# A change to a kernel

A Trainium2 kernel in raw Bass. Each change is traced through the code before it is run; then its result is given, and at the end why.

## The reference

~~~python
import numpy as np
import jax
import jax.numpy as jnp
def _softmax(x, axis=-1):
    return jax.nn.softmax(x, axis=axis)
def _gelu(x):
    return jax.nn.gelu(x, approximate=True)
def _silu(x):
    return jax.nn.silu(x)
def _sigmoid(x):
    return jax.nn.sigmoid(x)
def _layernorm(x, axis=-1, eps=1e-05):
    m = jnp.mean(x, axis=axis, keepdims=True)
    v = jnp.var(x, axis=axis, keepdims=True)
    return (x - m) / jnp.sqrt(v + eps)
def _scatter_add(tgt, idx, src, axis=0):
    return tgt.at[idx].add(src)
def _segment_sum(src, seg, n):
    return jax.ops.segment_sum(src, seg, n)
kernel_name = 'mk_adj_preln_d1_adj_r2_42ec4a'
def setup_inputs(seed: int=0):
    np.random.seed(seed)
    _w = jnp.asarray
    def _rec_inputs():
        import jax
        import jax.numpy as jnp
        _gk = jax.random.key(seed)
        x = -0.001003 + 1 * jax.random.normal(jax.random.fold_in(_gk, 1), (6144, 128), jnp.float32)
        _a = jax.random.bernoulli(jax.random.fold_in(_gk, 2), 0.000651042, (6144, 6144))
        adj = _a.astype(jnp.int32)
        return (x, adj)
    x, adj = _rec_inputs()
    def _L0_gnn_setup():
        import jax, jax.numpy as jnp
        import numpy as np
        M = 6144
        N = 6144
        D = 128
        TEMPERATURE = 0.07
        NEG_PAD = jnp.float32(-2 ** 32 + 1)
        key = jax.random.key(seed)
        k1, k2, k3, k4 = jax.random.split(key, 4)
        xx_anchor = jax.random.normal(k1, (M, D), dtype=jnp.float32)
        inp = jax.random.normal(k2, (N, D), dtype=jnp.float32)
        adj = (jax.random.uniform(k3, (M, N)) < 0.002).astype(jnp.int32)
        limit = jnp.sqrt(6.0 / (D + D)).astype(jnp.float32)
        weight = jax.random.uniform(k4, (D, D), minval=-limit, maxval=limit, dtype=jnp.float32)
        return {'xx_anchor': xx_anchor, 'input': inp, 'adj': adj, 'weight': weight}
    _L0_gnn_all = _L0_gnn_setup()
    _L0_gnn_in = {k: v for k, v in _L0_gnn_all.items() if k in ('input', 'weight')}
    del _L0_gnn_all
    return {'x': x, 'adj': adj, 'L0_gnn_input': _L0_gnn_in['input'], 'L0_gnn_weight': _L0_gnn_in['weight']}
def reference(x, adj, L0_gnn_input, L0_gnn_weight):
    import jax
    import jax.numpy as jnp
    def _L0_gnn_ref(xx_anchor, input, adj, weight):
        import jax, jax.numpy as jnp
        import numpy as np
        M = 6144
        N = 6144
        D = 128
        TEMPERATURE = 0.07
        NEG_PAD = jnp.float32(-2 ** 32 + 1)
        anchor_adj = jnp.einsum('md,de,ne->mn', xx_anchor, weight, input)
        scores = jnp.where(adj > 0, anchor_adj, NEG_PAD)
        atten = jax.nn.softmax(scores / TEMPERATURE, axis=1)
        return atten @ input
    h = jnp.maximum(_layernorm(x, axis=-1), 0.0)
    x = x + _L0_gnn_ref(h, L0_gnn_input, adj, L0_gnn_weight)
    return x
_drawn_inputs = setup_inputs
def setup_inputs(seed=0):
    import zlib
    import numpy as np
    out = dict(_drawn_inputs(seed))
    spreads = {}
    factors = {}
    for name, (base, spread) in spreads.items():
        noise = np.random.default_rng([zlib.crc32(name.encode()), seed]).standard_normal(out[name].shape)
        drawn = base * np.exp(spread * noise) if base else spread * noise
        out[name] = jnp.asarray(drawn.astype(out[name].dtype))
    for name, factor in factors.items():
        out[name] = (out[name] * factor).astype(out[name].dtype)
    return out
~~~

## The kernel

This version passes the check below. Parts that the changes do not touch are left out, as marked.

~~~python
import concourse.bass as bass
from concourse import mybir
from contextlib import ExitStack
def gnn_masked_attention_kernel(
    nc: bass.Bass,
    x: bass.AP,
    adj: bass.AP,
    nodes: bass.AP,
    weight: bass.AP,
    out: bass.AP,
):
    fp32 = mybir.dt.float32
    fp16 = mybir.dt.float16
    int32 = mybir.dt.int32
    uint32 = mybir.dt.uint32
# ... lines 16 to 18 left out
    M, D = x.shape
    N = nodes.shape[0]
    P = 128
    TILES = M // P
    BLOCKS = N // P
    TURN = 512
    TURNS = N // TURN
    PER_TURN = TURN // P
    SCORE = 1024
    SCORES = N // SCORE
    CONV = 2048
    CONVS = N // CONV
    PER_CONV = CONV // SCORE
# ... lines 32 to 34 left out
    PARTS = 4
    PART = BLOCKS // PARTS
    PART_TURNS = TURNS // PARTS
# ... lines 38 to 44 left out
    PRESENT_STEP = -2.0 ** 40
    ABSENT = 2.0 ** 39
    TEMPERATURE = 0.07
# ... lines 48 to 70 stand in the diff
    out_v = out.rearrange("(t p) d -> t p d", p=P)
    nodes_v = nodes.rearrange("(j b p) d -> j p b d", p=P, b=NODE_PART)
    ctx = ExitStack()
    with ctx:
        def sb(name, shape, dt):
            return ctx.enter_context(nc.sbuf_tensor(name, shape, dt))
        def pb(name, shape, dt):
            return ctx.enter_context(nc.psum_tensor(name, shape, dt))
        def sem(name):
            return ctx.enter_context(nc.semaphore(name))
        yT_hi = sb("yT_hi", [P, N], fp16)
# ... lines 82 to 94 stand in the diff
        h_split = sb("h_split", [P, 2, 2, D], fp16)
        x_ln = sb("x_ln", [P, 2, D], fp32)
        x_res = sb("x_res", [P, 2, D], fp32)
        fin_a = sb("fin_a", [P, 2, D], fp32)
        fin = sb("fin", [P, 2, D], fp32)
        ident = sb("ident", [P, P], fp32)
# ... lines 101 to 107 left out
        neg_max = sb("neg_max", [P, 2, 1], fp32)
        chunk_sum = sb("chunk_sum", [P, 2, SUMS], fp32)
# ... lines 110 to 119 left out
        scale = scale_bits[:, :].bitcast(fp32)
# ... lines 121 to 124 left out
        y_field = sb("y_field", [P, 1], int32)
        y_down = sb("y_down", [P, 1], int32)
        y_scale_bits = sb("y_scale_bits", [P, 1], int32)
        y_unscale_bits = sb("y_unscale_bits", [P, 1], int32)
        y_scale = y_scale_bits[:, :].bitcast(fp32)
# ... lines 130 to 140 stand in the diff
        nodes_bank = [ps_s[i][:, TURN:2 * TURN] for i in range(2)]
        y_bank = ps_t + [ps_o]
        Y_BANKS = BANKS + 1
        top_areas = [ps_t[2][:, 0:P], ps_o[:, 0:P]]
        w_in = sem("w_in")
# ... lines 146 to 152 stand in the diff
        half_done = sem("half_done")
        coded = sem("coded")
# ... lines 155 to 183 left out
        split_freed = sem("split_freed")
# ... lines 185 to 189 left out
        v_lo_pool_done = sem("v_lo_pool_done")
        scores_made = sem("scores_made")
        masked = sem("masked")
# ... lines 193 to 200 stand in the diff
        hi_e_done = sem("hi_e_done")
        lo_e_done = sem("lo_e_done")
        sp_waited = sem("sp_waited")
        hi_done = sem("hi_done")
        pv_done = sem("pv_done")
# ... lines 206 to 211 left out
        dve_waited = sem("dve_waited")
        def loads(u, s):
# ... lines 214 to 315 stand in the diff
                    sp.sem_inc(sp_waited, 1)
                    sp.dma_start_transpose(hT[:, nxt, :, :], h_split[:, nxt, :, :].rearrange("p s n -> p (s n)"))\
# ... lines 318 to 326 stand in the diff
            steps(sp, step)
        @block.gpsimd
        def _(pool):
            nc.gpsimd.memset(ident[:, :], 0.0).then_inc(ident_zero, 1)
            nc.gpsimd.memset(minus_half[:, :], -0.5).then_inc(half_done, 1)
            pool.wait_ge(ident_zero, 1)
            nc.gpsimd.affine_select(out=ident[:, :], in_=ident[:, :], compare_op=ALU.not_equal, fill=1.0,
                                    base=0, pattern=[[-1, P]], channel_multiplier=1).then_inc(ident_done, 1)
            pool.wait_ge(half_done, 1)
            def make_h(u, s):
                pool.wait_ge(aggr_done, u + 1)
                pool.sem_inc(pool_waited, 1)
                nc.gpsimd.tensor_scalar(var_eps[:, s, :], mean_var[:, s, 1:2], EPS, H_SCALE ** -2, ALU.add, ALU.mult)\
                    .then_inc(var_done, 1)
                pool.wait_ge(var_done, u + 1)
                nc.gpsimd.tensor_tensor(rstd[:, s, :], var_eps[:, s, :], minus_half[:, :], ALU.pow)\
                    .then_inc(rstd_done, 1)
                pool.wait_ge(rstd_done, u + 1)
                pool.sem_inc(pool_waited, 1)
                nc.gpsimd.tensor_scalar(h_centred[:, s, :], x_ln[:, s, :], mean_var[:, s, 0:1], 0.0,
                                        ALU.subtract, ALU.max).then_inc(h_centred_done, 1)
                pool.wait_ge(h_centred_done, u + 1)
                if isinstance(u, int) and 2 <= u < 2 + H_TENSOR:
                    pool.wait_ge(h_turned, u - 1)
                pool.sem_inc(pool_waited, 1)
                nc.gpsimd.tensor_scalar(h[:, s, :], h_centred[:, s, :], rstd[:, s, :], 1.0, ALU.mult, ALU.mult)\
                    .then_inc(h_done, 1)
            def split_h(u, s):
                pool.wait_ge(h_done, u + 1)
                if not (isinstance(u, int) and u < 2 + H_TENSOR):
                    pool.wait_ge(hT_in[s], h_turns(u - 2, s))
                pool.sem_inc(pool_waited, 1)
                nc.gpsimd.tensor_scalar(h_split[:, s, 0, :], h[:, s, :], 1.0, 1.0, ALU.mult, ALU.mult)\
                    .then_inc(h_hi_done, 1)
# ... lines 361 to 370 stand in the diff
                pool.wait_ge(scale_steps, 4)
                pool.wait_ge(v_hi_done, i + 1)
                nc.gpsimd.tensor_scalar(nodes_raw[:, blocks, :], nodes_raw[:, blocks, :], scale, 1.0,
                                        ALU.mult, ALU.mult).then_inc(v_scaled, 1)
# ... lines 375 to 411 stand in the diff
                act.wait_ge(h_turned, u + 1)
# ... lines 413 to 452 stand in the diff
                    act.wait_ge(scale_steps, 4)
                blocks = slice(i * PART, (i + 1) * PART)
                nc.scalar.activation(v[:, blocks, 0, :], nodes_raw[:, blocks, :], ACT.Copy, scale=scale)\
# ... lines 456 to 464 stand in the diff
                nc.scalar.activation(yT_hi[:, k * TURN:(k + 1) * TURN], y_bank[k % Y_BANKS][:, :], ACT.Copy,
                                     scale=y_scale).then_inc(y_hi_done, 1)
            for u in range(2):
                act.dma_start(x_ln[:, u, :], x_v[u]).then_inc(x_ln_in[u], 16)
            for k in range(TURNS):
                act.wait_ge(nodes_turned, k + 1)
                nc.scalar.activation(nodesT[:, k * TURN:(k + 1) * TURN], nodes_bank[k % 2], ACT.Copy)\
# ... lines 472 to 475 left out
                if k == TURNS - 2:
                    y_hi(0)
            for k in range(TURNS):
                if k > 0:
# ... lines 480 to 518 stand in the diff
            act.dma_start(out_v[TILES - 1], fin[:, last, :]).then_inc(stored[last], 16)
            for s in range(2):
                act.wait_ge(stored[s], 16 * (TILES // 2))
        @block.vector
        def _(dve):
            def x_stats(u, s):
                dve.wait_ge(x_ln_in[s], loads(u, s))
                nc.vector.bn_stats(stats[:, s, :], x_ln[:, s, :]).then_inc(stats_done, 1)
                dve.wait_ge(stats_done, u + 1)
                dve.sem_inc(dve_waited, 1)
                nc.vector.bn_aggr(mean_var[:, s, :], stats[:, s, :]).then_inc(aggr_done, 1)
            def lo_h(u, s, area):
# ... lines 531 to 547 stand in the diff
                dve.wait_ge(masked, u * SCORES + SCORES)
                nc.vector.tensor_reduce(row_max[:, s, :], chunk_max[:, s, :], AX.X, ALU.max).then_inc(max_done, 1)
                dve.wait_ge(max_done, u + 1)
# ... lines 551 to 577 stand in the diff
                dve.wait_ge(recip_done, u + 1)
                nc.vector.tensor_scalar(inv_sum[:, s, :], recip[:, s, :], unscale, None, ALU.mult)\
                    .then_inc(inv_done, 1)
            def finish(u, s, free):
                dve.wait_ge(inv_done, u + 1)
                dve.wait_ge(x_res_in[s], loads(u, s))
                dve.wait_ge(pv_done, u * TURNS + TURNS)
                nc.vector.scalar_tensor_tensor(out=fin_a[:, s, :], in0=ps_o[:, 0:D], scalar=inv_sum[:, s, :],
                                               in1=x_res[:, s, :], op0=ALU.mult, op1=ALU.add)\
                    .then_inc(fin_a_done, 1)
                dve.wait_ge(fin_a_done, u + 1)
                if free:
                    dve.wait_ge(stored[s], loads(u - 2, s))
# ... lines 591 to 599 left out
            def y_scales():
# ... lines 601 to 608 left out
                nc.vector.tensor_scalar(y_down[:, :], y_field[:, :], float(LEAST_Y_FIELD << 23),
                                        float((2 * 127 + Y_TOP) << 23), ALU.max, ALU.subtract).then_inc(y_steps, 1)
                dve.wait_ge(y_steps, 2)
                nc.vector.tensor_scalar(y_scale_bits[:, :], y_down[:, :], -1.0, None, ALU.mult).then_inc(y_steps, 1)
                nc.vector.tensor_scalar(y_unscale_bits[:, :], y_field[:, :], float(LEAST_Y_FIELD << 23),
                                        float(Y_TOP << 23), ALU.max, ALU.subtract).then_inc(y_steps, 1)
# ... lines 615 to 617 left out
            def nodes_scale():
# ... lines 619 to 624 left out
                nc.vector.tensor_scalar(unscale_bits[:, :], field[:, :], float(LEAST_FIELD << 23),
                                        float(NODES_TOP << 23), ALU.max, ALU.subtract).then_inc(scale_steps, 1)
# ... lines 627 to 641 left out
            nc.vector.tensor_copy(wT, ps_o[:, 0:D]).then_inc(wT_done, 1)
# ... lines 643 to 656 left out
            for u in range(2):
                lo_h(u, u, ps_s[u])
            for k in range(TURNS):
                y_lo(k)
                if k == 1:
                    nodes_scale()
# ... lines 663 to 717 stand in the diff
        def _(pe):
            def turn_h(u, s, area):
                pe.wait_ge(h_done, u + 1)
                nc.tensor.transpose(area[:, 0:P], h[:, s, :], ident[:, :]).then_inc(h_turned, 1)
            def score(s, j, i):
                part, y, q = ((0, yT_hi, 0), (0, yT_lo, 0), (0, yT_hi, 1), (0, yT_lo, 1),
                              (1, yT_hi, 0), (1, yT_hi, 1))[i]
                cols = slice(j * SCORE + q * 512, j * SCORE + (q + 1) * 512)
                made = nc.tensor.matmul(ps_s[j % 2][:, q * 512:(q + 1) * 512], hT[:, s, part, :], y[:, cols],
                                        start=(part == 0 and y is yT_hi), stop=(part == 1))
                if i == 5:
                    made.then_inc(scores_made, 1)
# ... lines 730 to 748 stand in the diff
                    pe.wait_ge(v_lo_pool_done, k // PART_TURNS + 1)
                for b in range(PER_TURN):
                    blk = k * PER_TURN + b
                    nc.tensor.matmul(ps_o[:, 0:2 * D], hi[b], v[:, blk, :, :].rearrange("p s d -> p (s d)"),
                                     start=(order == 0 and b == 0), stop=(order == TURNS - 1 and b == PER_TURN - 1),
                                     skip_group_check=True)
                    made = nc.tensor.matmul(ps_o[:, 0:D], lo[b], v[:, blk, 0, :],
# ... lines 756 to 769 stand in the diff
                multiply(E_FIRST + m, hi, lo, E_FIRST + m, at)
            pe.wait_ge(ident_done, 1)
            pe.wait_ge(w_in, 16)
            nc.tensor.transpose(ps_o[:, 0:D], w, ident[:, :]).then_inc(w_turned, 1)
            pe.wait_ge(w_spread, 1)
            nc.tensor.transpose(top_areas[0], spread_w, ident[:, :]).then_inc(w_sums_turned, 1)
# ... lines 776 to 783 left out
            for k in range(TURNS):
# ... lines 785 to 797 left out
                if k == TURNS - 3:
                    pe.wait_ge(nodes_spread, 1)
                    nc.tensor.transpose(top_areas[1], spread_nodes, ident[:, :]).then_inc(nodes_tops_turned, 1)
# ... lines 801 to 804 left out
            def first_scores(j):
                if j == 0:
                    pe.wait_ge(hT_lo_done, 2)
                    pe.wait_ge(nodesT_done, TURNS)
                pe.wait_ge(y_lo_done, 2 * (j + 1))
                scores_ready(0, j)
                for i in range(6):
                    score(0, j, i)
            for k in range(Y_BANKS, TURNS):
                make_y(k)
                if k % 2 == 1:
# ... lines 816 to 852 stand in the diff
    import concourse.bacc as _bacc
# ... lines 854 to 866 left out
~~~

## The check

Each version is built for the chip and then run in the instruction-level simulator with its race detector on. The run must end, and the outputs must be finite and agree with the reference within bounds. A version can fail by a data race, a semaphore race, a deadlock, NaN or inf, wrong values, a read of memory that it has not written, or a refusal by the build. The simulator fills memory that was never written with NaN and refuses most reads of bytes that still belong to an earlier tile.

## Change 1, to the kernel above

~~~diff
--- before.py
+++ after.py
@@ -48,23 +48,23 @@
     LOWEST = -3.0e38
     BANKS = 3
     SLOTS = 6
-    D_TURNS = 3
-    P_TURNS = 3
-    E_TURNS = 6
-    E_FIRST = D_TURNS + P_TURNS
+    P_TURNS = 4
+    E_TURNS = TURNS - P_TURNS
+    E_FIRST = P_TURNS
     E_COLS = E_TURNS * TURN
     E_PART = 2
     E_PARTS = E_TURNS // E_PART
     QUAD = 32
     QUADS = P // QUAD
-    S_AT = ((1, 5), (2, 0), (2, 1), (2, 2), (2, 3), (2, 4))
-    D_BANK = (2, 1, 2)
-    P_BANK = (0, 1, 0)
-    E_SUMS = 2
-    SUMS = D_TURNS + 1 + E_SUMS
+    P_BANK = (0, 1, 2, 0)
+    E_SUMS = E_PARTS
+    SUMS = 1 + E_SUMS
+    EARLY_E = 4
+    PROBS = 3
     H_TENSOR = 3
     HEAD = 3
-    TAIL = 5
+    TAIL = 9
+    UNROLL = 6
     LAST = TILES - 1
     adj_v = adj.rearrange("(t p) n -> t p n", p=P)
     x_v = x.rearrange("(t p) d -> t p d", p=P)
@@ -82,13 +82,12 @@
         yT_lo = sb("yT_lo", [P, N], fp16)
         v = sb("v", [P, BLOCKS, 2, D], fp16)
         nodes_raw = sb("nodes_raw", [P, BLOCKS, D], fp32)
-        probs = sb("probs", [P, 2, N], fp32)
-        adj_i = sb("adj_i", [P, 2, CONVS, CONV], int32)
+        probs = sb("probs", [P, PROBS, N], fp32)
+        adj_i = sb("adj_i", [P, CONVS, CONV], int32)
         pT_hi = sb("pT_hi", [P, BANKS, TURN], fp16)
         pT_lo = sb("pT_lo", [P, BANKS, TURN], fp16)
-        split = sb("split", [P, D_TURNS, 2, TURN], fp16)
-        pT_dma = sb("pT_dma", [P, D_TURNS, 2 * PER_TURN, P], fp16)
         squares_own = sb("squares_own", [P, QUADS, E_TURNS * PER_TURN, QUAD], fp32)
+        pT_e_hi = sb("pT_e_hi", [P, E_COLS], fp16)
         hT = sb("hT", [P, 2, 2, P], fp16)
         h_centred = sb("h_centred", [P, 2, D], fp32)
         h = sb("h", [P, 2, D], fp32)
@@ -130,11 +129,11 @@
         y_unscale = y_unscale_bits[:, :].bitcast(fp32)
         exp_scale = sb("exp_scale", [P, 1], fp32)
         nodesT = probs[:, 1, :]
-        w, wT, spread_w, spread_nodes = [pT_dma[:, 0, 2 * i:2 * i + 2, :].rearrange("q b d -> q (b d)").bitcast(fp32)
-                                         for i in range(4)]
-        freed = nodes_raw[:, 0:2 * PART, :].rearrange("q b d -> q (b d)")
-        squares = [squares_own, freed.rearrange("q (b k i) -> q b k i", b=QUADS, i=QUAD)]
-        pT_e = [nodes_raw[:, i * PART:(i + 1) * PART, :].rearrange("q b d -> q (b d)").bitcast(fp16) for i in range(2, PARTS)]
+        w, wT, spread_w, spread_nodes = [squares_own[:, i, 0:PER_TURN, :].rearrange("q k i -> q (k i)") for i in range(QUADS)]
+        freed = nodes_raw[:, :, :].rearrange("q b d -> q (b d)")
+        squares = [squares_own, freed[:, 0:E_COLS].rearrange("q (b k i) -> q b k i", b=QUADS, i=QUAD)]
+        pT_e = [pT_e_hi[:, :], freed[:, E_COLS:E_COLS + E_COLS // 2].bitcast(fp16)]
+        V_SQUARES = -(-E_COLS // (PART * D))
         ps_s = [pb(f"ps_s{i}", [P, SCORE], fp32) for i in range(2)]
         ps_t = [pb(f"ps_t{i}", [P, TURN], fp32) for i in range(BANKS)]
         ps_o = pb("ps_o", [P, 512], fp32)
@@ -146,7 +145,8 @@
         nodes_in = [sem(f"nodes_in{i}") for i in range(NODE_PARTS)]
         x_ln_in = [sem(f"x_ln_in{i}") for i in range(2)]
         x_res_in = [sem(f"x_res_in{i}") for i in range(2)]
-        adj_in = [[sem(f"adj_in{i}_{c}") for c in range(CONVS)] for i in range(2)]
+        adj_in = [sem(f"adj_in{c}") for c in range(CONVS)]
+        adj_first_in = [sem(f"adj_first_in{c}") for c in range(CONVS)]
         stored = [sem(f"stored{i}") for i in range(2)]
         ident_zero = sem("ident_zero")
         ident_done = sem("ident_done")
@@ -193,8 +193,6 @@
         max_done = sem("max_done")
         neg_max_done = sem("neg_max_done")
         exp_done = sem("exp_done")
-        exp_d_done = sem("exp_d_done")
-        turned_in = [sem(f"turned_in{i}") for i in range(D_TURNS)]
         exp_e_done = sem("exp_e_done")
         squared = sem("squared")
         exchanged = [sem(f"exchanged{i}") for i in range(2)]
@@ -214,102 +212,79 @@
             return u * 8 + (16 - 8 * s)
         def h_turns(u, s):
             return u * 8 + (8 * s - 16)
-        def split_d_count(t, q):
-            return t * (D_TURNS + P_TURNS) + (q + 1)
-        def split_p_count(t, q):
-            return t * (D_TURNS + P_TURNS) + (D_TURNS + 1 + q)
-        def hi_d_count(t, q):
-            if q == 0 and not (isinstance(t, int) and t == 0):
-                return t * (D_TURNS + P_TURNS)
-            return t * (D_TURNS + P_TURNS) + (q + 1)
-        def hi_p_count(t, q):
-            return t * (D_TURNS + P_TURNS) + (D_TURNS + 1, D_TURNS + 2, D_TURNS + (3 if isinstance(t, int) and t == LAST else 4))[q]
+        def split_count(t, q):
+            return t * P_TURNS + (q + 1)
         def columns(turn, turns=1):
             return slice(turn * TURN, (turn + turns) * TURN)
-        def exchanged_part(s, first, turns):
-            part = probs[:, s, columns(E_FIRST, E_TURNS)].rearrange("q (a k i) -> q a k i", a=QUADS, i=QUAD)
-            return part[:, :, first * PER_TURN:(first + turns) * PER_TURN, :]
+        def exchanged_part(r, c):
+            return probs[:, r, columns(E_FIRST + E_PART * c, E_PART)].rearrange("q (a k i) -> q a k i", a=QUADS, i=QUAD)
         def e_halves(half, first, turns):
             return half[:, first * TURN:(first + turns) * TURN].rearrange("q (k a i) -> q a k i", a=QUADS, i=QUAD)
         def exchanges(u, s):
             return u * 128 + (256 - 128 * s)
-        def adjacency(s, c):
-            return adj_i[:, s, c, :]
-        def codes(s, c):
-            return adjacency(s, c).bitcast(uint32)
+        def adjacency(u, c):
+            if isinstance(u, int) and u == 1:
+                return probs[:, 2, c * CONV:(c + 1) * CONV].bitcast(int32)
+            return adj_i[:, c, :]
+        def codes(u, c):
+            return adjacency(u, c).bitcast(uint32)
         def has(at, ahead):
             return at is None or at + ahead < TILES
         def steps(eng, step):
             for t in range(HEAD):
-                step(t, t % 2, t)
-            with eng.Fori(HEAD, TILES - TAIL, 2) as i:
-                step(i, 1, None)
-                step(i + 1, 0, None)
+                step(t, t % 2, t % PROBS, t)
+            with eng.Fori(HEAD, TILES - TAIL, UNROLL) as i:
+                for k in range(HEAD, HEAD + UNROLL):
+                    step(i + (k - HEAD) if k > HEAD else i, k % 2, k % PROBS, None)
             for t in range(TILES - TAIL, TILES):
-                step(t, t % 2, t)
+                step(t, t % 2, t % PROBS, t)
         block = ctx.enter_context(nc.Block())
         @block.sync
         def _(sp):
             def load_x(u, s):
                 sp.dma_start(x_ln[:, s, :], x_v[u]).then_inc(x_ln_in[s], 16)
-            def load_adj(u, s, c):
-                sp.dma_start(adjacency(s, c), adj_v[u][:, c * CONV:(c + 1) * CONV]).then_inc(adj_in[s][c], 16)
-            def next_adj(u, s, c):
-                sp.wait_ge(masked, u * SCORES + (PER_CONV * (c + 1) - 2 * SCORES))
-                load_adj(u, s, c)
+            def load_adj(u, c):
+                landed = adj_first_in[c] if isinstance(u, int) and u == 1 else adj_in[c]
+                sp.dma_start(adjacency(u, c), adj_v[u][:, c * CONV:(c + 1) * CONV]).then_inc(landed, 16)
+            def next_adj(u, c):
+                before = 2 if isinstance(u, int) and u == 2 else 1
+                sp.wait_ge(masked, u * SCORES + (PER_CONV * (c + 1) - before * SCORES))
+                load_adj(u, c)
             sp.dma_start(w, weight).then_inc(w_in, 16)
             for i in range(NODE_PARTS):
                 blocks = slice(i * NODE_PART, (i + 1) * NODE_PART)
                 sp.dma_start(nodes_raw[:, blocks, :], nodes_v[i]).then_inc(nodes_in[i], 16)
             for c in range(CONVS):
-                load_adj(0, 0, c)
+                load_adj(0, c)
             sp.dma_start(x_res[:, 0, :], x_v[0]).then_inc(x_res_in[0], 16)
             for c in range(CONVS):
-                load_adj(1, 1, c)
+                load_adj(1, c)
             for u in range(2, 4):
                 sp.wait_ge(h_done, u - 1)
                 load_x(u, u % 2)
-            for c in range(2):
-                next_adj(2, 0, c)
-            def exchange(s, quads):
+            for c in range(CONVS):
+                next_adj(2, c)
+            def exchange(s, r, quads):
                 for a in quads:
                     for b in range(QUADS):
-                        first = E_FIRST * TURN + a * (E_COLS // QUADS)
-                        sp.dma_start(probs[b * QUAD:(b + 1) * QUAD, s, first:first + E_COLS // QUADS],
-                                     squares[s][a * QUAD:(a + 1) * QUAD, b, :, :].rearrange("j k i -> j (k i)"))\
+                        to = probs[b * QUAD:(b + 1) * QUAD, r, columns(E_FIRST, E_TURNS)]
+                        sp.dma_start(to.rearrange("j (c a x) -> j c a x", a=QUADS, c=E_PARTS)[:, :, a, :],
+                                     squares[s][a * QUAD:(a + 1) * QUAD, b, :, :].rearrange("j (c k) i -> j c (k i)", c=E_PARTS))\
                             .then_inc(exchanged[s], 16)
             def exchange_ready(u):
                 sp.wait_ge(squared, u * E_SUMS + E_SUMS)
                 sp.sem_inc(sp_waited, 1)
-            def turn_d(u, q):
-                sp.wait_ge(split_freed, split_d_count(u, q))
-                sp.sem_inc(sp_waited, 1)
-                if not (isinstance(u, int) and u == 0):
-                    sp.wait_ge(pv_done, u * TURNS + (2 * q + 1 - TURNS))
-                sp.sem_inc(sp_waited, 1)
-                sp.dma_start_transpose(pT_dma[:, q, :, :], split[:, q, :, :].rearrange("p s n -> p (s n)"))\
-                    .then_inc(turned_in[q], 16)
-            turn_d(0, 0)
-            turn_d(0, 1)
             exchange_ready(0)
-            exchange(0, range(QUADS))
-            next_adj(2, 0, 2)
-            next_adj(3, 1, 0)
-            def step(t, par, at):
+            exchange(0, 0, range(QUADS))
+            def step(t, par, r, at):
                 nxt = 1 - par
-                turn_d(t, 2)
-                if has(at, 3):
-                    next_adj(t + 3, nxt, 1)
+                if has(at, 2) and at != 0:
+                    next_adj(t + 2, 2)
                 if has(at, 4):
                     sp.wait_ge(h_done, t + 3)
                     load_x(t + 4, par)
                 if has(at, 3):
-                    next_adj(t + 3, nxt, 2)
-                if has(at, 1):
-                    turn_d(t + 1, 0)
-                if has(at, 4):
-                    next_adj(t + 4, par, 0)
-                if has(at, 3):
+                    next_adj(t + 3, 0)
                     sp.wait_ge(scores_made, t * SCORES + 2 * SCORES)
                     sp.sem_inc(sp_waited, 1)
                     sp.wait_ge(h_split_done, t + (4 - H_TENSOR))
@@ -318,9 +293,11 @@
                         .then_inc(hT_in[nxt], 16)
                 if has(at, 1):
                     exchange_ready(t + 1)
-                    exchange(nxt, range(0, 3))
-                    turn_d(t + 1, 1)
-                    exchange(nxt, range(3, QUADS))
+                    exchange(nxt, (r + 1) % PROBS, range(0, 2))
+                if has(at, 3):
+                    next_adj(t + 3, 1)
+                if has(at, 1):
+                    exchange(nxt, (r + 1) % PROBS, range(2, QUADS))
                     if at != 0:
                         sp.wait_ge(fin_done, t)
                     sp.dma_start(x_res[:, nxt, :], x_v[t + 1]).then_inc(x_res_in[nxt], 16)
@@ -361,10 +338,13 @@
                 pool.wait_ge(h_hi_done, u + (1 - H_TENSOR))
                 nc.gpsimd.tensor_tensor(h_split[:, s, 1, :], h[:, s, :], h_split[:, s, 0, :], ALU.subtract)\
                     .then_inc(h_split_done, 1)
-            def convert(u, s, c):
-                pool.wait_ge(adj_in[s][c], loads(u, s))
+            def convert(u, c):
+                if isinstance(u, int) and u == 1:
+                    pool.wait_ge(adj_first_in[c], 16)
+                else:
+                    pool.wait_ge(adj_in[c], 16 if isinstance(u, int) and u == 0 else u * 16)
                 pool.sem_inc(pool_waited, 1)
-                nc.gpsimd.tensor_scalar(codes(s, c), adjacency(s, c), PRESENT_STEP, ABSENT, ALU.mult, ALU.add)\
+                nc.gpsimd.tensor_scalar(codes(u, c), adjacency(u, c), PRESENT_STEP, ABSENT, ALU.mult, ALU.add)\
                     .then_inc(coded, 1)
             def v_lo_pool(i):
                 blocks = slice(i * PART, (i + 1) * PART)
@@ -375,37 +355,43 @@
                 pool.wait_ge(v_scaled, i + 1)
                 nc.gpsimd.tensor_tensor(v[:, blocks, 1, :], nodes_raw[:, blocks, :], v[:, blocks, 0, :], ALU.subtract)\
                     .then_inc(v_lo_pool_done, 1)
-            def lo_e(u, s, m):
-                pool.wait_ge(hi_e_done, u * E_PARTS + (m // E_PART + 1))
+            def lo_e(u, r, m):
+                c, g = m // E_PART, m % E_PART
+                pool.wait_ge(hi_e_done, u * E_PARTS + (c + 1))
                 pool.sem_inc(pool_waited, 1)
                 hi, lo = [e_halves(half, m, 1) for half in pT_e]
-                nc.gpsimd.tensor_tensor(lo, exchanged_part(s, m, 1), hi, ALU.subtract).then_inc(lo_e_done, 1)
+                nc.gpsimd.tensor_tensor(lo, exchanged_part(r, c)[:, :, g * PER_TURN:(g + 1) * PER_TURN, :], hi, ALU.subtract)\
+                    .then_inc(lo_e_done, 1)
             make_h(0, 0)
             make_h(1, 1)
             for u in range(2):
                 for c in range(CONVS):
-                    convert(u, u, c)
+                    convert(u, c)
             v_lo_pool(0)
             make_h(2, 0)
             v_lo_pool(1)
-            convert(2, 0, 0)
+            convert(2, 0)
             v_lo_pool(2)
             v_lo_pool(3)
-            convert(2, 0, 1)
             pool.wait_ge(v_lo_pool_done, PARTS)
-            def step(t, par, at):
-                nxt = 1 - par
+            def step(t, par, r, at):
+                if at != 0:
+                    for m in range(E_TURNS - E_PART, E_TURNS):
+                        lo_e(t - 1, (r - 1) % PROBS, m)
                 if has(at, 2):
-                    convert(t + 2, par, 2)
+                    convert(t + 2, 1)
                 if has(at, 3):
-                    make_h(t + 3, nxt)
-                    split_h(t + 3, nxt)
-                for m in range(E_TURNS):
-                    lo_e(t, par, m)
+                    make_h(t + 3, 1 - par)
+                    split_h(t + 3, 1 - par)
+                if has(at, 2):
+                    convert(t + 2, 2)
+                for m in range(E_TURNS - E_PART):
+                    lo_e(t, r, m)
                 if has(at, 3):
-                    convert(t + 3, nxt, 0)
-                    convert(t + 3, nxt, 1)
+                    convert(t + 3, 0)
             steps(pool, step)
+            for m in range(E_TURNS - E_PART, E_TURNS):
+                lo_e(LAST, LAST % PROBS, m)
         @block.scalar
         def _(act):
             def hi_h(u, s):
@@ -413,40 +399,21 @@
                 if u == 2:
                     act.wait_ge(scores_made, SCORES)
                 nc.scalar.activation(hT[:, s, 0, :], ps_s[s][:, 0:P], ACT.Copy).then_inc(hT_hi_done, 1)
-            def exp_p(u, s):
+            def exp_p(u, s, r):
                 act.wait_ge(neg_max_done, u + 1)
-                part = probs[:, s, columns(D_TURNS, P_TURNS)]
+                part = probs[:, r, columns(0, P_TURNS)]
                 nc.scalar.activation(part, part, ACT.Exp, bias=neg_max[:, s, :], scale=exp_scale[:, :],
-                                     accum_out=chunk_sum[:, s, D_TURNS:D_TURNS + 1]).then_inc(exp_done, 1)
-            def exp_e(u, s, i):
+                                     accum_out=chunk_sum[:, s, 0:1]).then_inc(exp_done, 1)
+            def exp_e(u, s, r, c):
                 act.wait_ge(neg_max_done, u + 1)
-                turns = E_TURNS // E_SUMS
-                part = probs[:, s, columns(E_FIRST + i * turns, turns)]
+                part = probs[:, r, columns(E_FIRST + E_PART * c, E_PART)]
                 nc.scalar.activation(part, part, ACT.Exp, bias=neg_max[:, s, :], scale=exp_scale[:, :],
-                                     accum_out=chunk_sum[:, s, D_TURNS + 1 + i:D_TURNS + 2 + i]).then_inc(exp_e_done, 1)
-            def d_bank(q):
-                return ps_t[D_BANK[q]][:, :]
-            def exp_d(u, s, q):
-                act.wait_ge(neg_max_done, u + 1)
-                if not (isinstance(u, int) and u == 0):
-                    act.wait_ge(split_freed, (split_d_count(u - 1, 2), split_p_count(u - 1, 1), split_d_count(u, 0))[q])
-                elif q == 2:
-                    act.wait_ge(split_freed, 1)
-                nc.scalar.activation(d_bank(q), probs[:, s, columns(q)], ACT.Exp,
-                                     bias=neg_max[:, s, :], scale=exp_scale[:, :],
-                                     accum_out=chunk_sum[:, s, q:q + 1]).then_inc(exp_d_done, 1)
-            def hi_d(u, q):
-                act.wait_ge(exp_d_done, u * D_TURNS + (q + 1))
-                if not (isinstance(u, int) and u == 0):
-                    act.wait_ge(turned_in[q], u * 16)
-                nc.scalar.activation(split[:, q, 0, :], d_bank(q), ACT.Copy).then_inc(hi_done, 1)
-            def hi_e(u, s, c, at):
+                                     accum_out=chunk_sum[:, s, 1 + c:2 + c]).then_inc(exp_e_done, 1)
+            def hi_e(u, s, r, c, at):
                 act.wait_ge(exchanged[s], exchanges(u, s))
-                if at == 0:
-                    act.wait_ge(v_lo_pool_done, PARTS - 1)
-                else:
+                if at != 0:
                     act.wait_ge(pv_done, u * TURNS + (E_FIRST + E_PART * (c + 1) - TURNS))
-                nc.scalar.activation(e_halves(pT_e[0], E_PART * c, E_PART), exchanged_part(s, E_PART * c, E_PART), ACT.Copy)\
+                nc.scalar.activation(e_halves(pT_e[0], E_PART * c, E_PART), exchanged_part(r, c), ACT.Copy)\
                     .then_inc(hi_e_done, 1)
             def v_hi(i):
                 if i == 0:
@@ -456,9 +423,11 @@
                     .then_inc(v_hi_done, 1)
             def hi_p(t, q, at):
                 act.wait_ge(turned, t * P_TURNS + (q + 1))
-                if at != 0:
-                    act.wait_ge(pv_done, t * TURNS + (2 * q + 2 - TURNS))
-                nc.scalar.activation(pT_hi[:, q, :], ps_t[P_BANK[q]][:, :], ACT.Copy).then_inc(hi_done, 1)
+                if P_BANK.index(P_BANK[q]) != q:
+                    act.wait_ge(pv_done, t * TURNS + (P_BANK.index(P_BANK[q]) + 1))
+                elif at != 0:
+                    act.wait_ge(pv_done, t * TURNS + (max(k for k in range(P_TURNS) if P_BANK[k] == P_BANK[q]) + 1 - TURNS))
+                nc.scalar.activation(pT_hi[:, P_BANK[q], :], ps_t[P_BANK[q]][:, :], ACT.Copy).then_inc(hi_done, 1)
             def y_hi(k):
                 act.wait_ge(y_steps, 3)
                 act.wait_ge(y_made, k + 1)
@@ -480,39 +449,31 @@
                     y_hi(k)
                 if k >= 5 and k % 2 == 1:
                     v_hi((k - 5) // 2)
-            for q in range(2):
-                exp_d(0, 0, q)
-                hi_d(0, q)
-            for i in range(E_SUMS):
-                exp_e(0, 0, i)
-            exp_p(0, 0)
-            exp_d(0, 0, 2)
-            hi_d(0, 2)
-            def step(t, par, at):
+            exp_p(0, 0, 0)
+            for c in range(E_PARTS):
+                exp_e(0, 0, 0, c)
+            def step(t, par, r, at):
                 nxt = 1 - par
-                hi_p(t, 0, at)
+                n = (r + 1) % PROBS
                 if at == 0:
                     hi_h(2, 0)
-                else:
+                if has(at, 1):
+                    for c in range(3):
+                        exp_e(t + 1, nxt, n, c)
+                for q in range(2):
+                    hi_p(t, q, at)
+                if at != 0:
                     act.wait_ge(fin_done, t)
                     act.dma_start(out_v[t - 1], fin[:, nxt, :]).then_inc(stored[nxt], 16)
-                hi_p(t, 1, at)
                 if has(at, 1):
-                    exp_d(t + 1, nxt, 0)
-                    hi_d(t + 1, 0)
-                    exp_e(t + 1, nxt, 0)
-                hi_p(t, 2, at)
-                hi_e(t, par, 0, at)
+                    exp_e(t + 1, nxt, n, 3)
+                hi_e(t, par, r, 0, at)
+                for q in range(2, P_TURNS):
+                    hi_p(t, q, at)
+                for c in range(1, E_PARTS):
+                    hi_e(t, par, r, c, at)
                 if has(at, 1):
-                    exp_e(t + 1, nxt, 1)
-                hi_e(t, par, 1, at)
-                hi_e(t, par, 2, at)
-                if has(at, 1):
-                    exp_d(t + 1, nxt, 1)
-                    hi_d(t + 1, 1)
-                    exp_p(t + 1, nxt)
-                    exp_d(t + 1, nxt, 2)
-                    hi_d(t + 1, 2)
+                    exp_p(t + 1, nxt, n)
             steps(act, step)
             act.wait_ge(fin_done, TILES)
             last = (TILES - 1) % 2
@@ -531,17 +492,17 @@
                 dve.wait_ge(hT_hi_done, u + 1)
                 nc.vector.tensor_tensor(hT[:, s, 1, :], area[:, 0:P], hT[:, s, 0, :], ALU.subtract)\
                     .then_inc(hT_lo_done, 1)
-            def mask(u, s, j):
+            def mask(u, s, r, j):
                 c = j // PER_CONV
                 dve.wait_ge(coded, u * CONVS + (c + 1))
-                if j >= 3 and not (isinstance(u, int) and u < 2):
-                    dve.wait_ge(lo_e_done, (u - 2) * E_TURNS + E_TURNS)
+                if j >= 2 and not (isinstance(u, int) and u < PROBS):
+                    dve.wait_ge(lo_e_done, (u - PROBS) * E_TURNS + E_PART * (j - 1))
                 dve.wait_ge(scores_made, u * SCORES + (j + 1))
                 dve.sem_inc(dve_waited, 1)
                 c, part = j // PER_CONV, j % PER_CONV
                 nc.vector.tensor_tensor_reduce(
-                    out=probs[:, s, j * SCORE:(j + 1) * SCORE],
-                    in0=ps_s[j % 2][:, :], in1=codes(s, c)[:, part * SCORE:(part + 1) * SCORE],
+                    out=probs[:, r, j * SCORE:(j + 1) * SCORE],
+                    in0=ps_s[j % 2][:, :], in1=codes(u, c)[:, part * SCORE:(part + 1) * SCORE],
                     scale=1.0, scalar=LOWEST, op0=ALU.subtract, op1=ALU.max,
                     accum_out=chunk_max[:, s, j:j + 1]).then_inc(masked, 1)
             def find_max(u, s):
@@ -551,27 +512,21 @@
                 nc.vector.tensor_scalar(neg_max[:, s, :], row_max[:, s, :], exp_scale[:, :], -1.0, ALU.mult, ALU.mult)\
                     .then_inc(neg_max_done, 1)
             def lo_p(t, q):
-                dve.wait_ge(hi_done, hi_p_count(t, q))
-                nc.vector.tensor_tensor(pT_lo[:, q, :], ps_t[P_BANK[q]][:, :], pT_hi[:, q, :], ALU.subtract)\
+                dve.wait_ge(hi_done, split_count(t, q))
+                nc.vector.tensor_tensor(pT_lo[:, P_BANK[q], :], ps_t[P_BANK[q]][:, :], pT_hi[:, P_BANK[q], :], ALU.subtract)\
                     .then_inc(split_freed, 1)
-            def lo_d(u, q):
-                dve.wait_ge(hi_done, hi_d_count(u, q))
-                nc.vector.tensor_tensor(split[:, q, 1, :], ps_t[D_BANK[q]][:, :], split[:, q, 0, :],
-                                        ALU.subtract).then_inc(split_freed, 1)
-            def turn_squares(u, s, i):
-                dve.wait_ge(exp_e_done, u * E_SUMS + (i + 1))
+            def turn_squares(u, s, r, c):
+                dve.wait_ge(exp_e_done, u * E_SUMS + (c + 1))
                 if isinstance(u, int) and u == 1:
-                    dve.wait_ge(v_lo_pool_done, 2)
+                    dve.wait_ge(v_lo_pool_done, V_SQUARES)
                 elif not (isinstance(u, int) and u == 0):
                     dve.wait_ge(exchanged[s], exchanges(u - 2, s))
-                turns = E_TURNS // E_SUMS
-                of = probs[:, s, columns(E_FIRST + i * turns, turns)].rearrange("q (k b j) -> q b k j", b=QUADS, j=QUAD)
-                nc.vector.transpose(squares[s][:, :, i * turns * PER_TURN:(i + 1) * turns * PER_TURN, :], of)\
-                    .then_inc(squared, 1)
+                of = probs[:, r, columns(E_FIRST + E_PART * c, E_PART)].rearrange("q (k b j) -> q b k j", b=QUADS, j=QUAD)
+                blocks = E_PART * PER_TURN
+                nc.vector.transpose(squares[s][:, :, c * blocks:(c + 1) * blocks, :], of).then_inc(squared, 1)
             def invert_sum(u, s):
                 dve.wait_ge(exp_done, u + 1)
                 dve.wait_ge(exp_e_done, u * E_SUMS + E_SUMS)
-                dve.wait_ge(exp_d_done, u * D_TURNS + D_TURNS)
                 nc.vector.reduce_sum(row_sum[:, s, :], chunk_sum[:, s, :], AX.X).then_inc(sum_done, 1)
                 dve.wait_ge(sum_done, u + 1)
                 nc.vector.reciprocal(recip[:, s, :], row_sum[:, s, :]).then_inc(recip_done, 1)
@@ -663,55 +618,49 @@
                 if k == 7:
                     x_stats(2, 0)
                 if k >= 5 and k % 2 == 1:
-                    mask(0, 0, (k - 5) // 2)
-            mask(0, 0, SCORES - 2)
-            mask(0, 0, SCORES - 1)
+                    mask(0, 0, 0, (k - 5) // 2)
+            mask(0, 0, 0, SCORES - 2)
+            mask(0, 0, 0, SCORES - 1)
             find_max(0, 0)
-            mask(1, 1, 0)
-            lo_d(0, 0)
-            mask(1, 1, 1)
-            lo_d(0, 1)
-            turn_squares(0, 0, 0)
-            mask(1, 1, 2)
-            turn_squares(0, 0, 1)
-            mask(1, 1, 3)
-            mask(1, 1, 4)
-            def step(t, par, at):
+            mask(1, 1, 1, 0)
+            mask(1, 1, 1, 1)
+            x_stats(3, 1)
+            for c in range(E_PARTS):
+                turn_squares(0, 0, 0, c)
+                mask(1, 1, 1, 2 + c)
+            find_max(1, 1)
+            def step(t, par, r, at):
                 nxt = 1 - par
+                n, m = (r + 1) % PROBS, (r + 2) % PROBS
+                def next_mask(j):
+                    if has(at, 2):
+                        mask(t + 2, par, m, j)
+                def next_squares(c):
+                    if has(at, 1):
+                        turn_squares(t + 1, nxt, n, c)
+                if at == 0:
+                    lo_h(2, 0, ps_s[0])
+                next_mask(0)
+                next_squares(0)
+                next_mask(1)
                 if at != 0:
                     finish(t - 1, nxt, at is None or at > 2)
-                lo_d(t, 2)
+                next_squares(1)
                 lo_p(t, 0)
-                if has(at, 1):
-                    mask(t + 1, nxt, 5)
-                    if at == 0:
-                        lo_h(2, 0, ps_s[0])
-                    find_max(t + 1, nxt)
                 lo_p(t, 1)
-                if has(at, 2):
-                    mask(t + 2, par, 0)
-                if at == 0:
-                    x_stats(3, 1)
+                next_mask(2)
+                next_squares(2)
                 lo_p(t, 2)
-                if has(at, 1):
-                    lo_d(t + 1, 0)
-                if has(at, 2):
-                    mask(t + 2, par, 1)
-                if has(at, 1):
-                    turn_squares(t + 1, nxt, 0)
-                if has(at, 2):
-                    mask(t + 2, par, 2)
-                if has(at, 1):
-                    turn_squares(t + 1, nxt, 1)
-                if has(at, 2):
-                    mask(t + 2, par, 3)
-                if has(at, 1):
-                    lo_d(t + 1, 1)
+                lo_p(t, 3)
+                next_mask(3)
+                next_squares(3)
+                next_mask(4)
                 invert_sum(t, par)
-                if has(at, 2):
-                    mask(t + 2, par, 4)
                 if has(at, 4):
                     x_stats(t + 4, par)
+                next_mask(5)
+                if has(at, 2):
+                    find_max(t + 2, par)
             steps(dve, step)
             finish(TILES - 1, (TILES - 1) % 2, True)
         @block.tensor
@@ -730,19 +679,16 @@
             def scores_ready(u, j):
                 if not (isinstance(u, int) and u == 0 and j < 2):
                     pe.wait_ge(masked, u * SCORES + (j - 1))
-            def turn(t, par, q, at):
+            def turn(t, r, q, at):
                 if q == 0:
                     pe.wait_ge(exp_done, t + 1)
-                if q == 0 and at != 0:
-                    pe.wait_ge(split_freed, split_p_count(t - 1, 2))
-                elif q == 1:
-                    pe.wait_ge(split_freed, split_d_count(t, 1))
-                elif q == 2:
-                    pe.wait_ge(split_freed, split_p_count(t, 0))
-                first = (D_TURNS + q) * TURN
+                if P_BANK.index(P_BANK[q]) != q:
+                    pe.wait_ge(split_freed, split_count(t, P_BANK.index(P_BANK[q])))
+                elif at != 0:
+                    pe.wait_ge(split_freed, split_count(t - 1, max(k for k in range(P_TURNS) if P_BANK[k] == P_BANK[q])))
                 for b in range(PER_TURN):
                     made = nc.tensor.transpose(ps_t[P_BANK[q]][:, b * P:(b + 1) * P],
-                                               probs[:, par, first + b * P:first + (b + 1) * P], ident[:, :])
+                                               probs[:, r, q * TURN + b * P:q * TURN + (b + 1) * P], ident[:, :])
                 made.then_inc(turned, 1)
             def multiply(k, hi, lo, order, at):
                 if at == 0:
@@ -756,14 +702,10 @@
                                             start=False, stop=(order == TURNS - 1 and b == PER_TURN - 1),
                                             skip_group_check=True)
                 made.then_inc(pv_done, 1)
-            def product_d(t, q, at):
-                pe.wait_ge(turned_in[q], t * 16 + 16)
-                multiply(q, [pT_dma[:, q, b, :] for b in range(PER_TURN)],
-                         [pT_dma[:, q, PER_TURN + b, :] for b in range(PER_TURN)], 2 * q, at)
             def product_p(t, q, at):
-                pe.wait_ge(split_freed, split_p_count(t, q))
-                multiply(D_TURNS + q, [pT_hi[:, q, b * P:(b + 1) * P] for b in range(PER_TURN)],
-                         [pT_lo[:, q, b * P:(b + 1) * P] for b in range(PER_TURN)], 2 * q + 1, at)
+                pe.wait_ge(split_freed, split_count(t, q))
+                multiply(q, [pT_hi[:, P_BANK[q], b * P:(b + 1) * P] for b in range(PER_TURN)],
+                         [pT_lo[:, P_BANK[q], b * P:(b + 1) * P] for b in range(PER_TURN)], q, at)
             def product_e(t, m, at):
                 pe.wait_ge(lo_e_done, t * E_TURNS + (m + 1))
                 hi, lo = [[half[:, m * TURN + b * P:m * TURN + (b + 1) * P] for b in range(PER_TURN)] for half in pT_e]
@@ -816,37 +758,43 @@
                     first_scores((k - 5) // 2)
             for j in range(SCORES - 2, SCORES):
                 first_scores(j)
-            for j in range(SCORES - 1):
+            for j in range(SCORES):
                 scores_ready(1, j)
                 for i in range(6):
                     score(1, j, i)
-            def scores(t, par, slot, at):
-                ahead, j = S_AT[slot]
-                if has(at, ahead):
-                    scores_ready(t + ahead, j)
+            pe.wait_ge(masked, SCORES + 5)
+            turn_h(2, 0, ps_s[0])
+            def scores(t, par, j, at):
+                if has(at, 2):
+                    scores_ready(t + 2, j)
                     if j == 0:
                         if at == 0:
                             pe.wait_ge(hT_lo_done, H_TENSOR)
                         else:
                             pe.wait_ge(hT_in[par], h_turns(t + 2, par))
                     for i in range(6):
-                        score((par + ahead) % 2, j, i)
-            def step(t, par, at):
-                for slot in range(3):
-                    turn(t, par, slot, at)
-                    scores(t, par, slot, at)
-                    if slot == 0 and at == 0:
-                        pe.wait_ge(masked, SCORES + 5)
-                        turn_h(2, 0, ps_s[0])
-                    if slot == 0 and at != 0:
+                        score(par, j, i)
+            def step(t, par, r, at):
+                for j in range(2):
+                    scores(t, par, j, at)
+                    if at != 0:
+                        for m in range(EARLY_E + 2 * j, EARLY_E + 2 * j + 2):
+                            product_e(t - 1, m, None if at is None else at - 1)
+                for j in range(2, 4):
+                    for q in range(2 * j - 4, 2 * j - 2):
+                        turn(t, r, q, at)
+                    scores(t, par, j, at)
+                    if j == 2 and at != 0:
                         pe.wait_ge(fin_done, t)
-                    product_d(t, slot, at)
-                    product_p(t, slot, at)
-                for slot in range(3, SLOTS):
-                    scores(t, par, slot, at)
-                    for m in range(2):
-                        product_e(t, 2 * (slot - 3) + m, at)
+                    for q in range(2 * j - 4, 2 * j - 2):
+                        product_p(t, q, at)
+                for j in range(4, SCORES):
+                    scores(t, par, j, at)
+                    for m in range(2 * j - 8, 2 * j - 6):
+                        product_e(t, m, at)
             steps(pe, step)
+            for m in range(EARLY_E, E_TURNS):
+                product_e(LAST, m, LAST)
 _INS = ["x", "adj", "L0_gnn_input", "L0_gnn_weight"]
 def kernel(**inputs):
     import numpy as _np
~~~

### Trace

1. The diff, in order.
- Constants: the D turns go. P_TURNS=4, E_TURNS=12-4=8, E_FIRST=4, E_COLS=4096, E_PARTS=4, E_SUMS=4, SUMS=5, PROBS=3, TAIL=9, UNROLL=6.
- Buffers: `probs` has three slots and `adj_i` one set of three chunks. `split` and `pT_dma` go, `pT_e_hi` comes. `w`, `wT`, `spread_w`, `spread_nodes` move to `squares_own`; `squares[1]` and `pT_e[1]` alias `nodes_raw`.
- Semaphores: `adj_in[c]` and `adj_first_in[c]` replace the pairs; `exp_d_done` and `turned_in` go.
- SP: loads, split exchange. Pool: `convert`, `lo_e` with a carry of two turns. ACT: `exp_p`, `exp_e` per part, `hi_p` on `P_BANK`. DVE: `mask` two tiles ahead. PE: scores two tiles ahead, `product_e` 4..7 carried into the next step.

2. Loop shape. TILES=6144/128=48, HEAD=3, TILES-TAIL=39. 36/6=6 trips, t=3..38, then 39..47. Body k=3..8: k%2 starts at 1, k%3 at 0; 6 is divisible by both, so i=3,9,.. keep parities. `has(None, 4)` inside the loop: the last t is 38, 38+4=42<48. Fine.

3. Space, per partition in bytes. yT_hi 12288, yT_lo 12288, v 48*2*128*2=24576, nodes_raw 24576, probs 3*24576=73728, adj_i 24576, pT_hi and pT_lo 3072 each, squares_own 4*32*32*4=16384, pT_e_hi 8192. Sum: 24576+24576+24576+73728+24576=172032; +6144=178176; +24576=202752. Small ones: hT 1024, and h_centred, x_ln, x_res, fin_a, fin, h at 1024 each, 7168 in all; h_split 1024; ident 512. That gives 211456. The usable figure in the Trainium skill (SBUF page) is about 208 KiB, leaving about 1,400. Left are statistics and [P,1] scalars: stats 2*6*4=48, chunk_max 2*6*4=48, chunk_sum 40, each [P,1] 4 bytes, maybe 40 of them; if each were padded to 32 bytes, 40 would be 1280. This is tight, but the names seen (about 30) fit. Lines 101 to 107, 110 to 119 and 121 to 124 are left out, so the total cannot be closed exactly. Compared with before: probs -24576 there, adj_i twice as large, split 3*2*512*2=6144, pT_dma 3*8*128*2=6144, squares_own 12288. New minus old: probs 49152 to 73728 (+24576), adj_i 49152 to 24576 (-24576), split and pT_dma -12288, squares_own +4096, pT_e_hi +8192. Net 0; chunk_sum goes 2*6*4=48 to 2*5*4=40. The total does not grow, so space is settled by a passing equal.

4. Aliases at the start. `squares_own[:, i, 0:4, :]` is 128 floats, contiguous, so the "(k i)" merge is legal. `w` and the rest are first overwritten by `turn_squares(0,0,0,0)`, whose output covers k 0..7 of every quadrant. Its chain is exp_e, neg_max, masks, scores, y_made, wT, so `w` and `wT` reads precede. `spread_w` and `spread_nodes` are read by PE transposes before the y scaling, which the scores follow. `freed[:, 0:4096]` is blocks 0..31; V_SQUARES=ceil(4096/1536)=3, parts 0..2 of 12 blocks, so 36 blocks, and DVE waits `v_lo_pool_done` 3. Part 3 is blocks 36..47, columns 4608..6143.

5. `pT_e[1]` is `freed[:, 4096:6144]`, 2048 fp32 = 4096 fp16, blocks 32..47, the part 2 tail and part 3. Writer: Pool `lo_e` after `pool.wait_ge(v_lo_pool_done, PARTS)`. ACT `v_hi` reads are ordered through `v_hi_done`. `pT_e[0]` is its own buffer, so hi_e(0) needs no wait. `nodesT = probs[:, 1, :]` is overwritten by mask(1,1,1,·); it was read by PE `make_y`, all y made before the scores. mask(1,..) waits scores_made 7 or more, in PE order after all `make_y`. Good. The DVE reads of `nodes_raw`, in `find_part_max`, are closed against `squares[1]` by DVE's own wait on `part_max_done`. Fine.

6. Adjacency of tile 1 in `probs[:, 2, ...]`. It is loaded by SP, coded by Pool, read by mask(1,·). probs slot 2 is next written by mask(2,0,2,0), in step 0 on DVE. Tile 1's masks 0..5 are all traced before step 0, and `mask(2,..,0)` waits `coded` 7 and scores_made 13. mask(1,5) reads in1 columns 5120..6143; mask(2,0) writes 0..1023. Is a wait present on DVE between them? scores_ready(2,0) waits masked 2*6-1=11, j=0; mask(1,5) is increment 12. mask(2,5) waits scores_ready masked 16. So each region j is read by increment 7+j and written after masked 11+j. For j=0: 11 covers 7. Fine. find_max(1) waits masked 12 as well.

7. Adjacency of tile 2 into `adj_i` c: next_adj(2,c), before=2, waits masked 12+2(c+1)-12=2(c+1): tile 0's masks of chunk c. Right. Tile 3: before=1, 18+2(c+1)-6=12+2(c+1), tile 2's masks of c. `u` as i+3 in the loop counts the same. `adj_in[c]` values: tile 0: 16, tile 2: 32=u*16, tile 3: 48. Tile 1 is on its own semaphore. Correct. Loads in flight share a semaphore? Tile 2's load follows masked, hence coded, hence the wait on 16. Good.

8. SP order. Preamble: next_adj(2, 0..2) waits masked up to 6, then exchange_ready(0), which waits squared 4. Step 0: `has(at,2) and at != 0` skips. next_adj(3,0) waits masked 14: mask(2,1). Step 0 DVE does next_mask(0), next_squares(0), next_mask(1). next_squares(0) for u=1 needs exp_e_done 5, issued by ACT step 0 after hi_h(2), and v_lo_pool_done 3. hi_h waits h_turned 3 and scores_made 6; PE turn_h(2) waits masked 11. `hT[:,0,0]` rewrite needs tile 0 scores only. lo_h(2,0) reads ps_s[0].

9. Does PE turn_h(2, ps_s[0]) collide with tile 1 scores in ps_s[0]? Scores j=4 of tile 1 is ps_s[0]; mask(1,4) is increment 11, awaited. Then score(2,0) writes ps_s[0] and waits hT_lo_done 3, after lo_h read it. Good. Banks of `ps_s` are 1024 fp32, two banks.

10. Preamble on DVE: x_stats(3,1) after mask(1,1). It waits x_ln_in[1]: loads(3,1)=3*8+8=32, with SP load_x(3) after `h_done` 2. mean_var[:,1] rewritten needs make_h(1) to have read it. SP's wait on h_done 2 covers both reads by tile 1, since h needs rstd. stats likewise. But is the aggr order right: aggr_done 4 after x_stats(2)? x_stats(2,0) comes at k==7. Good. x_stats(4) in step 0: x_ln_in[0], load_x(4) waits h_done 3; make_h(2) precedes. In step t, Pool make_h(t+3) runs; SP load_x(t+4) waits h_done t+3, tile t+2 in slot par, right.

11. Pool step 0. convert(2,1), make_h(3), split_h(3), convert(2,2), lo_e(0, 0..5), convert(3,0). make_h(3): u=3, 2<=3<5, wait h_turned 2. Step 0 needs mask(2,1) from convert(2,0), done in the preamble. mask(2,2) needs coded 8, from convert(2,1), wait adj_in[1]≥32, masked 4. Good. convert(3,0) waits adj_in[0] 48, from masked 14. No cycle: mask(2,0/1) wait only for scores and for convert(2,0), done in the preamble. Is h_split(3) gated by `u < 2+H_TENSOR`=5, no wait? split_h(4) also has none; slots 3→1, 4→0, first uses. split_h(5) waits hT_in[1], h_turns(5,1)=40-8=32? Here u-2 is passed in, so h_turns(3,1)=24+8-16=16, the first transpose on that slot. Good; h_turns(4,0)=16 too. SP waits scores_made t*6+12 before overwriting hT[nxt], tile t+1's scores.

12. Slot reuse in `probs`. In step t slot m=(t+2)%3 is tile t-1's. mask j=0,1 overwrites its P columns: PE read them in `turn` of step t-1, ahead of score(t+2,0) on PE, whose matmuls complete in program order (tensor engine page), and mask waits scores_made. mask j≥2 waits lo_e (t-1)*8+2(j-1): j=2 needs 2, j=5 needs 8, exactly part j-2, and lo_e follows hi_e. For t=1, u=3: 2..8. Closed.

13. Exchange layout. Row part c is 1024 columns = a4 × 256; source k 32 = 4×8, 8*32=256. Shapes [32,4,256] match. 16 DMAs × 16 = 256: exchanges(0,0)=256, (1,1)=256, (2,0)=512.

14. Bank reuse. q=3 uses bank 0: turn waits split_count(t,0)=4t+1, hi_p waits pv_done 12t+1, PE runs product_p(t,0) before turn 3. q=0 next tile waits split 4(t-1)+4 and pv 12(t-1)+4. q=1: pv 12(t-1)+2. Each matches the last user. At t=0 banks 0, 1 and 2 held y; exp_done 1 follows masks, scores and y_lo. `product_p(t,0)` starts ps_o after fin_done t. E products: hi_e c waits 12(t-1)+4+2(c+1), the readers of that part.

15. Small tiles. chunk_sum[nxt] is written by exp_e(t+1) after neg_max_done t+2, issued by find_max(t+1), behind invert_sum(t-1) on DVE, which waited sum_done. neg_max[par] is rewritten by find_max(t+2) after invert_sum(t), which awaited exp_done and all exp_e. x_res[nxt] is loaded after fin_done t.

16. Could step t deadlock? DVE: mask 0 (PE scores 0; convert(t+2,0) from Pool step t-1), squares 0 (ACT's first exp_e), mask 1 (PE after product_e(t-1,4,5), from hi_e(t-1,2) of ACT step t-1), finish (lo_e(t-1,7), Pool's first work in step t). PE turns 0,1 precede scores 2; hi_p 0,1 precede ACT's fin_done t. lo_p 0,1 let PE reach turns 2,3; ACT first does exp_e 3 and hi_e(t,0), whose exchange SP issued in step t-1. mask 2 needs convert(t+2,1), loaded in SP step t-1 after masked of tile t+1, j=3. mask 4 needs convert(t+2,2), loaded at SP's start of step t after tile t+1's masks. mask 5 needs scores 5, behind product_e(t,0,1), fed by hi_e(t,0). SP's exchange_ready(t+1) needs squares 3, which need no later SP work. No cycle.

17. Ends. t=47: PE does e 0..3, then EARLY_E..7 after the loop; Pool does lo_e(47,6..7). pv_done reaches 48*12; finish(47) waits 576. Tile 47's adjacency is loaded at t=44 (c 0,1) and t=45 (c 2).

18. Weighing. The riskiest access is tile 1's adjacency in `probs[:, 2]`, closed by `pe.wait_ge(masked, u * SCORES + (j - 1))`; next is `squares[1]` on `nodes_raw`, closed by `dve.wait_ge(v_lo_pool_done, V_SQUARES)`. No fault was found; the omitted lines are the residual risk. The forecast is a pass.

Verdict before the run: it passes the check (chance of passing: 87 in 100).

### Result

The version passed the check. It also gave the right result on a Trainium2 chip.

## Why change 1 passed

A near version deadlocked:

~~~text
DeadlockException: Deadlock detected!
simulate(): machine quiescent with 11 timeline(s) still parked — deadlock:
  Core 0: DVE waits for PL, PL waits for DVE.
  The program has branches, so an instruction said to be still to come may never run.
  Core 0: DVE is stuck at I-3019 (EventSemaphore, just before kernel.py:503): coded (Sem122) is 8 and must be >= 9. PL I-946 (TensorScalarPtr, kernel.py:347) would add 1, but comes 11 instructions after I-928, where PL is stuck; 45 more instructions would add to it.
[cut]
~~~

From that version to this one:

~~~diff
--- before.py
+++ after.py
@@ -625,4 +625,5 @@
             mask(1, 1, 1, 0)
             mask(1, 1, 1, 1)
+            x_stats(3, 1)
             for c in range(E_PARTS):
                 turn_squares(0, 0, 0, c)
@@ -655,6 +656,4 @@
                 next_squares(3)
                 next_mask(4)
-                if at == 0:
-                    x_stats(3, 1)
                 invert_sum(t, par)
                 if has(at, 4):
~~~

The easiest place to break is Pool's step 0. Its order is `convert(t + 2, 1)`, `make_h(t + 3, 1 - par)`, `split_h`, `convert(t + 2, 2)`. `make_h(3, 1)` begins with `pool.wait_ge(aggr_done, u + 1)`, here 4, and only `x_stats(3, 1)` supplies that increment. On DVE, `next_mask(4)` waits `coded` 2*3+3 = 9, which is `convert(2, 2)`.

The near version put `x_stats(3, 1)` behind `next_mask(4)`. DVE then waited for a conversion queued behind Pool's wait for DVE. The message shows this: `coded` is 8 and must be >= 9, DVE and PL wait for each other. That I-928 is the `aggr_done` wait is likely; the message does not name it.

This version runs `x_stats(3, 1)` before the first `turn_squares`. Its own wait, `x_ln_in[1]` at 32, needs only `load_x(3, 1)`, which SP issues after `h_done` 2. Later steps hold because `x_stats(t + 4, par)` runs one step ahead of its `make_h`.

The kernel before the change also had `x_stats(3, 1)` in step 0, but of tile 2's masks only `mask(t + 2, par, 0)` stood ahead of it. Its Pool queued `convert(t + 2, par, 2)` ahead of `make_h`. The rule, from code and message: an in-order queue may not wait for something that stands behind its own later signal.

The trace in hindsight. The forecast was right, but the decisive check is missing. Step 11 lists Pool's order and tests `make_h(3)` only for `h_turned` 2; step 16 says "mask 4 needs convert(t+2,2)" and declares "No cycle" without the `aggr_done` 4 wait ahead of that conversion. Step 10 does place `x_stats(3,1)` in the preamble and finds its load wait of 32, so the needed fact was on the page, unused.

Step 5 is false in "all y made before the scores": `first_scores` of tile 0 is interleaved with `make_y`; all of tile 1's scores follow every `make_y`, which is enough for slot 1.

Step 3's total rested on left-out lines and "about 30" scalars; its net growth of 0 recounts correctly, and the build settles the space. Step 4 leans on unprinted scaling lines.

To carry over. When a change reorders work on two in-order engines, list for each wait everything queued ahead of its producer, including the prologue's use of a helper such as `x_stats(3, 1)`, and check that none of it waits for something behind the waiter.
